# A change to a kernel

A Trainium2 kernel in Tile. Each change is traced through the code before it is run; then its result is given, and at the end why.

## The inputs

From the reference program:

~~~python
kernel_name = 'mk_seq_postln_d4_jaxref_r8_78e143'
~~~

The reference program's inputs, by name, type and shape:

~~~text
L0_attn_x: float32 [1, 1024, 256]
L0_attn_Wq: float32 [256, 2048]
L0_attn_Wk: float32 [256, 512]
L0_attn_Wv: float32 [256, 512]
L0_attn_Wo: float32 [2048, 256]
L0_attn_lam: float32 [16]
L0_ffn_Wr: float32 [256, 8]
L0_ffn_Wg: float32 [8, 256, 256]
L0_ffn_Wu: float32 [8, 256, 256]
L0_ffn_Wd: float32 [8, 256, 256]
L1_attn_Wq: float32 [256, 2048]
L1_attn_bq: float32 [2048]
L1_attn_Wk: float32 [256, 2048]
L1_attn_bk: float32 [2048]
L1_attn_Wv: float32 [256, 2048]
L1_attn_bv: float32 [2048]
L1_attn_Wo: float32 [2048, 256]
L1_attn_bo: float32 [256]
L1_ffn_w_gate_up: float32 [2048, 256]
L1_ffn_w_proj: float32 [256, 1024]
L2_attn_W_qkv: float32 [768, 256]
L2_attn_W_proj: float32 [256, 256]
L2_ffn_gate_W_packed: int32 [2048, 128]
L2_ffn_gate_scales: float32 [2048, 8]
L2_ffn_up_W_packed: int32 [2048, 128]
L2_ffn_up_scales: float32 [2048, 8]
L2_ffn_down_W_packed: int32 [256, 1024]
L2_ffn_down_scales: float32 [256, 64]
L3_attn_Wq: float32 [2048, 256]
L3_attn_Wk: float32 [512, 256]
L3_attn_Wv: float32 [512, 256]
L3_attn_Wo: float32 [256, 2048]
L3_attn_q_scale: float32 [128]
L3_attn_k_scale: float32 [128]
L3_ffn_router_w: float32 [64, 256]
L3_ffn_gate_up_proj: float32 [64, 128, 256]
L3_ffn_down_proj: float32 [64, 256, 64]
L3_ffn_shared_gate_w: float32 [64, 256]
L3_ffn_shared_up_w: float32 [64, 256]
L3_ffn_shared_down_w: float32 [256, 64]
L3_ffn_shared_expert_gate_w: float32 [1, 256]
~~~

## The kernel

This version passes the check below. Parts that the changes do not touch are left out, as marked.

~~~python
import math
from contextlib import ExitStack, contextmanager
import ml_dtypes
import numpy as np
import concourse.bass as bass
import concourse.tile as tile
from concourse import mybir
from concourse._compat import with_exitstack
from concourse.masks import make_causal_mask, make_identity
F32 = mybir.dt.float32
F32R = mybir.dt.float32r
BF16 = mybir.dt.bfloat16
# ... lines 13 to 17 left out
P = 128
T = 1024
NT = T // P
D = 256
NC = D // P
HALF = 512
PAD = 64
NEG = -1e30
LN_EPS = 1e-5
class Kit:
# ... lines 28 to 42 left out
    def scope(self, wide=2, **sizes):
        with ExitStack() as ctx:
            for n, b in sizes.items():
                self.pools[n] = ctx.enter_context(
                    self.tc.tile_pool(name=f"{n}_{self.count}", bufs=b, reuse_waits="tile")
# ... lines 48 to 58 left out
    def tile(self, pool, shape, dtype=F32, tag=None, bufs=None):
        self.count += 1
        tag = tag or pool
        return self.pools[pool].tile(
            list(shape), dtype, tag=tag, name=f"{tag}_{self.count}", bufs=bufs
        )
    def wide(self):
        return self.tile("wide", [P, 2 * HALF])
    def bank(self):
        return self.tile("bank", [P, HALF])
# ... lines 69 to 76 left out
    def constants(self):
# ... lines 78 to 99 left out
        self.xT = self.tile("state", [P, NC, PAD + T], tag="xT")
# ... lines 101 to 106 left out
        return self.tc.manual_schedule(engines={e.PE, e.Activation, e.DVE, e.Pool})
    def xcols(self, c, lo, n):
        return self.xT[:, c, PAD + lo : PAD + lo + n]
    def project(self, out, weight, lo, n):
        for c in range(NC):
            self.nc.tensor.matmul(
                out, lhsT=weight(c), rhs=self.xcols(c, lo, n), start=c == 0, stop=c == NC - 1
            )
    def project_rows(self, out, weight, lo, n=P):
        for c in range(NC):
            self.nc.tensor.matmul(
                out, lhsT=self.xcols(c, lo, n), rhs=weight(c), start=c == 0, stop=c == NC - 1
            )
    def transpose_two(self, t, split=False, parts=None):
        ps = self.bank()
        for c in range(NC):
            for i in range(2):
                at = (c * 2 + i) * P
                cols = slice(c, D, 2) if split else slice(c * P, (c + 1) * P)
# ... lines 126 to 128 left out
        ps = ps.rearrange("p (c n) -> p c n", c=NC)
# ... lines 130 to 133 left out
    def split2(self, x, high, low):
        self.nc.scalar.copy(high, x)
        self.nc.vector.tensor_tensor(low, x, high.bitcast(F32), ALU.subtract)
    def layernorm(self):
        for half in range(2):
# ... lines 139 to 141 left out
        tiles = range(4 * half, 4 * half + 4)
# ... lines 143 to 160 left out
    def exp_scores(self, scores, n, scale=None):
# ... lines 162 to 166 left out
        top, total, low = (st[:, i : i + 1] for i in range(3))
# ... lines 168 to 201 left out
    def ffn(self, chunks, count, hidden, beside=iter(())):
# ... lines 203 to 218 left out
    def add_ffn(self, acc, scale=None):
        nc = self.nc
        yT = [self.tile("p4", [P, T]) for _ in range(NC)]
        for half in range(2):
            cols = slice(half * HALF, (half + 1) * HALF)
# ... lines 224 to 242 left out
        for half in range(2):
# ... lines 244 to 259 left out
    def selector(self, n):
        t = self.tile("st", [3 * n, n], BF16, tag=f"select{n}", bufs=1)
        for i in range(3):
            cols = self.ident[: 3 * n, i * n : (i + 1) * n]
# ... lines 264 to 268 left out
class Pipe:
    def __init__(self, k):
        self.k, self.first, self.second, self.rest, self.queued = k, None, None, [], []
    def unit(self, query, key, blocks, pts, slot, scale=None):
# ... lines 273 to 275 left out
    def advance(self, new=None):
# ... lines 277 to 283 left out
        if self.second:
            probs, n, _, pts_, slot_ = self.second
            k.transpose_probs(probs, n // P, pts_, slot_)
        self.second = self.first
        self.first = None
# ... lines 289 to 300 left out
def window_masks(k):
# ... lines 302 to 304 left out
    for h in range(2):
        rows = slice(h * 64, h * 64 + 64)
        nc.gpsimd.memset(mask, 0.0)
        for first in range(2):
# ... lines 309 to 319 left out
    k.same = k.tile("mask", [P, P], BF16, tag="same")
    for h in (0, 64):
        rows = slice(h, h + 64)
# ... lines 323 to 326 left out
def attn0(k, a):
# ... lines 328 to 330 left out
    wk, wq, wo = [None] * 2, [None] * 4, [None] * 4
    def load_keys(i):
        wk[i] = k.weights(
            [P, NC, 512],
            a["L0_attn_Wk"][:, i * 512 : (i + 1) * 512].rearrange("(c p) f -> p c f", p=P),
        )
    def load(g):
        cols = slice(g * 512, (g + 1) * 512)
        wq[g] = k.weights(
            [P, NC, 512], a["L0_attn_Wq"][:, cols].rearrange("(c p) f -> p c f", p=P)
        )
# ... lines 342 to 348 left out
    wv = k.weights([P, NC, 512], a["L0_attn_Wv"].rearrange("(c p) f -> p c f", p=P))
    lam = k.tile("rope", [P, 4, 2], tag="lam", bufs=1)
    for pair in range(2):
# ... lines 352 to 359 left out
    def rotated(weight, half, first, second, scale):
        parts = []
# ... lines 362 to 378 left out
    keys, queries = {}, {}
    def operands(g, half):
        if half == 0:
            keys[g] = [k.tile("k", [P, PAD + T]) for _ in range(2)]
            for kt in keys[g]:
                nc.gpsimd.memset(kt[:, :PAD], 0.0)
        cols = slice(PAD + half * HALF, PAD + (half + 1) * HALF)
        yield from rotated(
            lambda i, c: wk[g // 2][:, c, (g % 2 * 2 + i) * P : (g % 2 * 2 + i + 1) * P],
            half, *(kt[:, cols].rearrange("p (b n) -> p b n", n=64) for kt in keys[g]), 0.125,
        )
        queries[g, half] = [k.tile("q", [P, 8, 2, 64]) for _ in range(2)]
        for pair in range(2):
            yield from rotated(
                lambda i, c: wq[g][:, c, (2 * pair + i) * P : (2 * pair + i + 1) * P],
                half, *(q[:, :, pair, :] for q in queries[g, half]), 1.0,
            )
    odd, even = [], []
    def make_values(t):
        vt = k.tile("v", [P, 512])
        ps = k.bank()
        k.project_rows(ps, lambda c: wv[:, c, :], t * P)
        nc.scalar.copy(vt, ps)
        odd.append(vt)
        vt = k.tile("v", [P, 512])
        if t == 0:
            nc.gpsimd.memset(vt[:64], 0.0)
        else:
            nc.sync.dma_start(out=vt[:64], in_=odd[t - 1][64:])
        nc.sync.dma_start(out=vt[64:], in_=odd[t][:64])
        even.append(vt)
    runs = [(g, half) for g in range(4) for half in range(2)]
    with k.in_order():
        for _ in operands(*runs[0]):
            pass
        units = [(g, t) for g in range(4) for t in range(NT)]
        ahead, made = iter(()), {}
        for i in range(len(units) + 3):
            ending = iter(())
            if i >= 3:
                g, t = units[i - 3]
                ending = attn0_values(k, t, g, made.pop(i - 3), (even, odd), wo[g])
            next(ending, None)
            if i - 1 in made:
                next(made[i - 1])
            if i < len(units):
                g, t = units[i]
                if t % 4 == 0:
                    for _ in ahead:
                        pass
                    at = i // 4 + 1
                    ahead = operands(*runs[at]) if at < len(runs) else iter(())
                    if t == 0 and 0 < g < 3:
                        load(g + 1)
                next(ahead, None)
                if g == 0:
                    make_values(t)
            next(ending, None)
            if i < len(units):
                made[i] = attn0_probs(k, t, g, queries[g, t // 4], keys[g], lam)
                next(made[i])
                if i % 2:
                    next(ahead, None)
            if i - 1 in made:
                made[i - 1] = next(made[i - 1])
            for _ in ending:
                pass
def attn0_probs(k, t, g, queries, keys, lam):
    nc = k.nc
    sc = k.wide()
    for r in range(2):
        rows = slice(r * 64, r * 64 + 64)
        mask = k.near_first if t == 0 else k.near
        nc.tensor.matmul(
            sc[:, r * HALF : (r + 1) * HALF].rearrange("p (f b n) -> p f b n", f=2, b=2),
            lhsT=k.same[rows], rhs=mask[rows].unsqueeze(1).to_broadcast([64, 2, 2, P]),
# ... lines 455 to 457 left out
    for f in range(2):
        for b in range(2):
            for r in range(2):
                rows = slice(r * 64, r * 64 + 64)
                nc.tensor.matmul(
                    sc[:, r, f, b, :],
                    lhsT=queries[f][rows, t % 4 * 2 + b].rearrange("p a n -> p (a n)"),
                    rhs=keys[f][rows, t * P + b * 64 : t * P + b * 64 + P],
# ... lines 466 to 473 left out
    for r in range(2):
        for f in range(2):
            for b in range(2):
                at = r * 4 + f * 2 + b
                nc.scalar.activation(
                    e[:, r, f, b, :], sc[:, r, f, b, :], AF.Exp, bias=top[:, at : at + 1],
                    accum_out=total[:, at : at + 1],
                )
    yield
    by = total.rearrange("p (r f b) -> p r f b", r=2, f=2)
# ... lines 484 to 490 left out
    for r in range(2):
        for b in range(2):
            nc.vector.scalar_tensor_tensor(
                diff[:, r, b, :], e[:, r, 1, b, :], factor[:, r, b : b + 1], e[:, r, 0, b, :],
                ALU.mult, ALU.add,
# ... lines 496 to 500 left out
    nc.vector.scalar_tensor_tensor(norm, by[:, :, 0, :], 1e-6, sums, ALU.mult, ALU.add)
# ... lines 502 to 506 left out
def attn0_values(k, t, g, four, values, wo):
    nc = k.nc
    ps = k.bank()
    for i in range(4):
        nc.tensor.transpose(ps[:, i * P : (i + 1) * P], four[:, i, :], k.ident)
    pt = k.tile("pt", [P, 2, 2, P])
    nc.scalar.copy(pt.rearrange("p r b n -> p (r b n)"), ps)
    yield
    out = k.bank()
    for b in range(2):
        nc.tensor.matmul(
            out[:, b * 256 : (b + 1) * 256].rearrange("p (r n) -> p r n", r=2),
            lhsT=values[b][t][:, g * P : (g + 1) * P], rhs=pt[:, :, b, :],
            start=True, stop=True,
        )
    oT = k.tile("ot", [P, 4, 2, 64])
    nc.scalar.copy(
# ... lines 524 to 540 left out
def ffn0(k, a):
    nc = k.nc
    blocks = 2 * T // P + 7
    gu = k.tile("gu", [P, 8, NC, 512])
    wd = k.tile("wd", [P, 8, NC, D])
    rows = k.tile("dram", [T, D], tag="moe_rows")
# ... lines 547 to 549 left out
    for tile_ in ternary_tiles[:2]:
        next(tile_)
    for half in range(2):
        nc.sync.dma_start(
            out=rows[half * HALF : (half + 1) * HALF, :].rearrange("(t p) d -> p t d", p=P),
            in_=k.x[:, 4 * half : 4 * half + 4, :],
        )
    for e in range(8):
        for i, n in enumerate(("L0_ffn_Wg", "L0_ffn_Wu")):
            nc.sync.dma_start(
                out=gu[:, e, :, i * D : (i + 1) * D], in_=a[n][e].rearrange("(c p) f -> p c f", p=P)
            )
        nc.sync.dma_start(out=wd[:, e], in_=a["L0_ffn_Wd"][e].rearrange("(c p) h -> p c h", p=P))
    def small(shape, dtype=F32):
        return k.tile("route", shape, dtype)
    before, all_ones = (k.tile("route", [P, P], BF16, tag=n, bufs=1) for n in ("before", "ones"))
# ... lines 566 to 570 left out
    count = k.tile("route", [P, P], I32, tag="count", bufs=1)
    nc.gpsimd.iota(count, pattern=[[1, P]], base=0, channel_multiplier=0)
    cols = k.tile("route", [P, P], tag="cols", bufs=1)
    nc.gpsimd.tensor_copy(cols, count)
    part = k.tile("route", [P, 1], I32, tag="part", bufs=1)
    nc.gpsimd.iota(part, pattern=[[1, 1]], base=0, channel_multiplier=1)
    place = k.tile("route", [P, 1], tag="place", bufs=1)
    nc.gpsimd.tensor_copy(place, part)
    ps = k.bank()[:, : NT * 8].rearrange("p (t e) -> p t e", t=NT)
    for t in range(NT):
        k.project_rows(ps[:, t, :], lambda c: wr[:, c, :], t * P)
# ... lines 582 to 587 left out
    chosen, mine = small([P, 2, NT]), k.tile("route", [P, 2, NT, 8], tag="mine", bufs=1)
    for i in range(2):
        nc.vector.tensor_copy(chosen[:, i, :], which[:, :, i])
    nc.vector.tensor_tensor(
        mine, cols[:, :8].unsqueeze(1).unsqueeze(1).to_broadcast([P, 2, NT, 8]),
# ... lines 593 to 596 left out
    nc.vector.tensor_tensor(taken[:, :NT, :], mine[:, 0], mine[:, 1], ALU.add)
# ... lines 598 to 608 left out
    nc.vector.tensor_scalar(number, rank[:, NT, :], 127.0, None, ALU.add)
    nc.vector.tensor_scalar(number, number, 7, None, ALU.logical_shift_right)
    sums = [small([P, 16]) for _ in range(4)]
# ... lines 612 to 614 left out
    for i, by in enumerate((1, 2, 4)):
        nc.vector.tensor_tensor(
            sums[i + 1][:, 8:], sums[i][:, 8:], sums[i][:, 8 - by : 16 - by], ALU.add
        )
    ends, starts = sums[3][:, 8:], sums[3][:, 7:15]
    at = k.tile("route", [P, NT, 8], tag="at", bufs=1)
    nc.vector.scalar_tensor_tensor(
        at, starts.unsqueeze(1).to_broadcast([P, NT, 8]), float(P), rank[:, :NT, :],
        ALU.mult, ALU.add,
    )
    nc.vector.tensor_tensor(
        mine, mine, at.unsqueeze(1).to_broadcast([P, 2, NT, 8]), ALU.mult
    )
    slot = small([P, 2 * NT])
    nc.vector.tensor_reduce(slot, mine.rearrange("p k t e -> p (k t) e"), axis=AX.X, op=ALU.add)
    slots = k.tile("route", [P, 2 * NT], I32, tag="slots", bufs=1)
# ... lines 631 to 634 left out
    is_column = k.tile("route", [P, 2 * NT, P], BF16, tag="is_column", bufs=1)
    is_block = k.tile("route", [P, 2, NT, 2, blocks], BF16, tag="is_block", bufs=1)
    nc.vector.tensor_tensor(
        is_column, cols.unsqueeze(1).to_broadcast([P, 2 * NT, P]),
        column.unsqueeze(2).to_broadcast([P, 2 * NT, P]), ALU.is_equal,
    )
    hit = k.tile("route", [P, 2, NT, blocks], tag="hit", bufs=1)
    nc.vector.tensor_tensor(
        hit.rearrange("p k t b -> p (k t) b"),
        cols[:, :blocks].unsqueeze(1).to_broadcast([P, 2 * NT, blocks]),
        block.unsqueeze(2).to_broadcast([P, 2 * NT, blocks]), ALU.is_equal,
    )
    nc.vector.tensor_scalar(is_block[:, :, :, 0, :], hit, place, None, ALU.mult)
    for i in range(2):
        nc.vector.tensor_tensor(
            is_block[:, i, :, 1, :], hit[:, i],
            cols[:, :NT].unsqueeze(2).to_broadcast([P, NT, blocks]), ALU.mult,
        )
    ps = k.bank()[:, : 2 * blocks].rearrange("p (i b) -> p i b", i=2)
# ... lines 654 to 658 left out
    low = small([P, blocks])
    nc.vector.tensor_copy(low, ps[:, 0, :])
    tokens = k.tile("route", [P, blocks], I32, tag="tokens", bufs=1)
    nc.vector.scalar_tensor_tensor(tokens, ps[:, 1, :], float(P), low, ALU.mult, ALU.add)
    passed = k.tile("route", [P, blocks, 7], tag="passed", bufs=1)
    nc.vector.tensor_tensor(
        passed, ends[:, :7].unsqueeze(1).to_broadcast([P, blocks, 7]),
        cols[:, :blocks].unsqueeze(2).to_broadcast([P, blocks, 7]), ALU.is_le,
    )
    expert = small([P, blocks])
    nc.vector.tensor_reduce(expert, passed, axis=AX.X, op=ALU.add)
    experts = k.tile("route", [P, blocks], I32, tag="experts", bufs=1)
    nc.vector.tensor_copy(experts, expert)
    prob = k.tile("route", [P, 2, NT], tag="prob", bufs=1)
    p1, p2 = prob[:, 0, :], prob[:, 1, :]
    nc.vector.tensor_tensor(p2, top[:, :, 1], top[:, :, 0], ALU.subtract)
    nc.scalar.activation(p2, p2, AF.Exp)
    nc.vector.tensor_scalar(p1, p2, 1.0, None, ALU.add)
# ... lines 677 to 684 left out
    for b in range(blocks):
        taken_rows[b] = k.tile("rows", [P, D])
        gather(taken_rows[b], rows, tokens[:, b : b + 1])
    def two_transposes(x):
        ps = k.bank()[:, :D]
# ... lines 690 to 692 left out
    def turned(b):
        xTs[b] = k.tile("xT", [P, NC, P])
        nc.vector.tensor_copy(xTs[b], two_transposes(taken_rows.pop(b)))
    def hidden(b):
        e = nc.tensor.value_load(experts[0:1, b : b + 1], min_val=0, max_val=7)
        ps, x = k.bank(), xTs.pop(b)
        for c in range(NC):
            nc.tensor.matmul(
                ps, lhsT=x[:, c, :], rhs=gu[:, bass.ds(e, 1), c, :],
# ... lines 702 to 707 left out
    def turned_hidden(b):
        e, h = hs.pop(b)
        hTs[b] = e, k.tile("hT", [P, NC, P])
        nc.scalar.copy(hTs[b][1], two_transposes(h))
    def down(b):
        e, h = hTs.pop(b)
        ps = k.bank()[:, :D]
        for c in range(NC):
            nc.tensor.matmul(
                ps, lhsT=h[:, c, :], rhs=wd[:, bass.ds(e, 1), c, :],
# ... lines 718 to 720 left out
        nc.scalar.copy(y, ps)
        nc.sync.dma_start(out=results[b * P : (b + 1) * P, :], in_=y)
    with k.in_order():
        turned(0)
        for b in range(blocks + 2):
# ... lines 726 to 733 left out
            tile_, late = divmod(b - 1, 2)
            if 0 <= tile_ < len(ternary_tiles):
                next(ternary_tiles[tile_], None)
                if not late and tile_ + 2 < len(ternary_tiles):
                    next(ternary_tiles[tile_ + 2])
    for t in range(NT):
        for i in range(2):
            y = k.tile("rows", [P, D])
            gather(y, results, slots[:, i * NT + t : i * NT + t + 1])
            nc.vector.scalar_tensor_tensor(
                k.x[:, t, :], y, prob[:, i, t : t + 1], k.x[:, t, :], ALU.mult, ALU.add
            )
def spread(k, select, combT, half):
    by = k.bank()[: select.shape[1]]
    k.nc.tensor.matmul(
        by, lhsT=select, rhs=combT[:, half * HALF : (half + 1) * HALF], start=True, stop=True
    )
    return by
def attn1(k, a):
# ... lines 753 to 757 left out
    wq, ws, queries, keys, values = [], {}, {}, {}, {}
    def load(g):
        cols = slice(g * 512, (g + 1) * 512)
        wk, wv = (
            k.weights([P, NC, 512], a[n][:, cols].rearrange("(c p) f -> p c f", p=P))
            for n in ("L1_attn_Wk", "L1_attn_Wv")
        )
        wo = k.weights([P, 4, D], a["L1_attn_Wo"][cols, :].rearrange("(h p) m -> p h m", p=P))
        bv = k.tile("bv", [P, 512])
        nc.sync.dma_start(out=bv, in_=a["L1_attn_bv"][cols].unsqueeze(0).to_broadcast([P, 512]))
        ws[g] = wk, wv, wo, bv
    for i in range(4):
        wq.append(
# ... lines 771 to 778 left out
    def make_queries(g, j):
        if j == 0:
            queries[g] = k.tile("q", [P, 4, T])
        ps = k.bank()[:, :256]
        k.project(ps, lambda c: wq[j // 4][:, c, (j % 4) * P : (j % 4 + 1) * P], g * 256, 256)
        nc.vector.tensor_scalar(
            queries[g].rearrange("p h (t j) -> p h t j", j=16)[:, :, :, j],
            ps.rearrange("p (h t) -> p h t", h=4), bq[:, j : j + 1], scale, ALU.add, ALU.mult,
        )
    def make_keys(g, h, half):
        if half == 0:
            keys[g, h] = k.tile("k", [P, T])
        ps, at = k.bank(), 4 * g + h
        k.project(ps, lambda c: ws[g][0][:, c, h * P : (h + 1) * P], half * HALF, HALF)
        nc.scalar.activation(
            keys[g, h][:, half * HALF : (half + 1) * HALF], ps, AF.Identity,
            bias=bk[:, at : at + 1],
        )
    def make_values(g, t):
        vt = values[g, t] = k.tile("v", [P, 512])
        ps = k.bank()
        k.project_rows(ps, lambda c: ws[g][1][:, c, :], t * P)
        nc.vector.tensor_tensor(vt, ps, ws[g][3], ALU.add)
    pieces = []
    for g in range(4):
        pieces += [(make_queries, g, j) for j in range(16)]
        pieces += [(make_keys, g, 0, 0)]
        pieces += [(make_values, g, t) for t in range(4)]
        pieces += [(make_keys, g, 0, 1)]
        pieces += [(make_keys, g, h, half) for h in (1, 2, 3) for half in range(2)]
        pieces += [(make_values, g, t) for t in range(4, 8)]
    done = set()
    def project_next():
        piece = pieces.pop(0)
        piece[0](*piece[1:])
        done.add(piece)
    def ensure(*piece):
        while piece not in done:
            project_next()
    units = [(g, h, half, s) for g in range(4) for h in range(4) for half in range(2) for s in range(4)]
# ... lines 819 to 832 left out
    def attend(g, h, half, pts):
        out = k.bank()
        for b in range(4 * half + 4):
            lo = max(0, b - 4 * half) * P
            nc.tensor.matmul(
                out[:, lo:], lhsT=values[g, b][:, h * P : (h + 1) * P],
# ... lines 839 to 842 left out
        oT = outs[g, h, half] = k.tile("ot", [P, HALF])
# ... lines 844 to 846 left out
    beside = ffn2_weights(k, a)
    with k.in_order():
        pipe = Pipe(k)
        for count, (g, h, half, s) in enumerate(units):
            if (h, half, s) == (0, 0, 1) and g < 3:
                load(g + 1)
            if s == 0:
                ensure(make_queries, g, 15)
                ensure(make_keys, g, h, half)
                pts = [k.tile("pt", [P, 4, HALF]) for _ in range(half + 1)]
            blocks = 4 * half + s + 1
            pipe.unit(
                queries[g][:, h, (blocks - 1) * P : blocks * P],
                lambda lo, n: keys[g, h][:, lo : lo + n], blocks, pts, s,
            )
            for _ in range(2):
# ... lines 863 to 865 left out
                if pieces[0][0] is make_values and pieces[0][2] >= 4 and g:
# ... lines 867 to 871 left out
            if s == 3:
                ensure(make_values, g, 4 * half + 3)
                pipe.then(attend(g, h, half, pts))
            for _ in range(2 if count % 4 == 3 else 1):
                next(beside, None)
        pipe.finish()
        for _ in beside:
            k.catch_up()
        k.catch_up()
def ternary(k, source, shape, out):
    nc = k.nc
    raw = k.tile("prep", shape, tag="raw", bufs=2)
# ... lines 884 to 886 left out
    size, sign, mean, over = (
        k.tile("prep", [P, HALF], BF16, tag=n, bufs=2) for n in ("size", "sign", "mean", "over")
# ... lines 889 to 892 left out
    ps = k.bank()
    nc.tensor.matmul(ps, lhsT=k.blocks, rhs=size, start=True, stop=True)
# ... lines 895 to 897 left out
    nc.vector.tensor_tensor(mean, mean, size, ALU.subtract)
    nc.vector.tensor_tensor(size, size, mean, ALU.add)
# ... lines 900 to 903 left out
def ffn1_weights(k, a):
    k.ternary = []
    for j in range(2):
        for n in ("gate", "up", "down"):
            k.ternary.append(k.tile("dram", [P, 2, HALF], BF16, tag=f"ternary_{n}{j}"))
            for i in range(2):
                out = k.ternary[-1][:, i, :]
                if n == "down":
                    at = (4 * j + 2 * i) * P
                    rows = a["L1_ffn_w_proj"][at : at + 2 * P, :]
                    rows = rows.rearrange("(n p) h -> p n h", p=P)
                    yield ternary(k, rows, [P, 2, D], out)
                else:
                    at = (j + (2 if n == "up" else 0)) * 512
                    rows = a["L1_ffn_w_gate_up"][i * P : (i + 1) * P, at : at + 512]
                    yield ternary(k, rows, [P, 512], out)
def ffn1(k, a):
    nc = k.nc
    tiles = [k.reload(t, F32R) for t in k.ternary]
    xs = [k.tile("parts", [P, NC, T], F32R) for _ in range(2)]
    for t in range(0, NT, 2):
        k.transpose_two(t, parts=xs)
    squares = k.tile("p4", [P, T])
    acc = [k.wide() for _ in range(NC)]
    def project(out, weight, lo):
        for c in range(NC):
            for i, part in enumerate(xs):
                nc.tensor.matmul(
                    out, lhsT=weight[:, c, :], rhs=part[:, c, lo : lo + HALF],
                    start=c == i == 0, stop=c == i == 1,
                )
    for i in range(8):
        gate, up, down = tiles[i // 4 * 3 : i // 4 * 3 + 3]
        cols = slice(i % 4 * P, (i % 4 + 1) * P)
        down = down.rearrange("p a (b h) -> p (a b) h", b=2)[:, i % 4, :]
        for half in range(2):
            g, u = k.bank(), k.bank()
            project(g, gate[:, :, cols], half * HALF)
            project(u, up[:, :, cols], half * HALF)
            s, h, square = (k.tile("t2", [P, HALF]) for _ in range(3))
            nc.scalar.activation(s, g, AF.Silu)
            nc.vector.tensor_tensor(h, s, u, ALU.mult)
            parts = [k.tile("t2", [P, HALF], F32R) for _ in range(2)]
            k.split2(h, *parts)
# ... lines 948 to 950 left out
            else:
                nc.scalar.activation(square, h, AF.Square)
                nc.gpsimd.tensor_tensor(total, total, square, ALU.add)
            for m in range(NC):
                for n, part in enumerate(parts):
                    nc.tensor.matmul(
                        acc[m][:, half * HALF : (half + 1) * HALF],
                        lhsT=down[:, m * P : (m + 1) * P], rhs=part,
                        start=i == n == 0, stop=i == 7 and n == 1,
                    )
    ps = k.bank()[:, :NT]
# ... lines 962 to 968 left out
def attn2(k, a):
    nc = k.nc
    wq, wk, wv = (
# ... lines 972 to 976 left out
    nc.vector.tensor_reduce(odd, k.ident[:, 1::2], axis=AX.X, op=ALU.add)
    nc.vector.tensor_scalar(sides, odd, -2.0, 1.0, ALU.mult, ALU.add)
    ones = []
    for pair in range(2):
        mark = k.tile("st", [P, 1])
        nc.vector.tensor_reduce(
            mark, k.ident.rearrange("p (h i) -> p h i", h=2)[:, :, 2 * pair : 2 * pair + 2],
            axis=AX.XY, op=ALU.add,
        )
        ones.append(k.tile("tops", [P, P], F32R, tag=f"ones{pair}", bufs=1))
        nc.vector.tensor_copy(ones[-1], mark.to_broadcast([P, P]))
    rows_of = []
    for shift, value in ((1, 1.0 / 16), (2, 1.0)):
        t = k.tile("tops", [P, 2 + HALF], F32R, tag=f"rows{shift}", bufs=1)
        nc.gpsimd.tensor_scalar(t[:, :2], k.ident[:, :2], 0.0, None, ALU.mult)
        for r in range(4):
            nc.gpsimd.tensor_scalar(
                t[:, 2:].rearrange("p (m r) -> p r m", r=4)[:, r, :], k.ident,
                value if r in (0, 2 // shift) else 0.0, None, ALU.mult,
            )
        rows_of.append((t, shift))
    pick = k.tile("const", [P, P], tag="pick")
    nc.gpsimd.tensor_copy(
        pick.rearrange("p (j i) -> p j i", i=32),
        k.ident[:, 16::32].unsqueeze(2).to_broadcast([P, 4, 32]),
    )
    tops = [k.tile("tops", [P, 4, P]) for _ in range(2)]
    for t in tops:
        nc.gpsimd.memset(t, 0.0)
    queries, keys = ([k.tile(n, [P, 2, T], F32R) for _ in range(4)] for n in "qk")
# ... lines 1007 to 1045 stand in the diff
        assert (ch, half) in ready
        for s in range(4):
            b = 4 * half + s
            for pair in range(2):
                to = top[:, s, 2 * pair :: 64]
                st = k.tile("st", [P, 2, 2]) if half else None
                for i, lo in enumerate((0, HALF)[: half + 1]):
                    n = min(HALF, (b + 1) * P - lo)
                    last = lo + n == (b + 1) * P
                    sc = k.wide().rearrange("p (h n) -> p h n", h=2)
                    for h in range(2):
                        nc.tensor.matmul(
                            sc[:, h, :n],
                            lhsT=queries[ch][rows(h, 64), pair, b * P : (b + 1) * P],
                            rhs=keys[ch][rows(h, 64), pair, lo : lo + n], start=True,
                            stop=not last, skip_group_check=True,
                        )
                    for h in range(2 if last else 0):
                        nc.tensor.matmul(
                            sc[:, h, n - P : n], lhsT=ident, rhs=causal, start=False, stop=True,
                            skip_group_check=True,
                        )
                    nc.vector.tensor_reduce(
                        st[:, i, :] if half else to, sc[:, :, :n], axis=AX.X, op=ALU.max,
                        negate=True,
                    )
                    if half and i:
                        nc.vector.tensor_tensor(to, st[:, 0, :], st[:, 1, :], ALU.min)
                    yield
# ... lines 1075 to 1085 stand in the diff
    def attend(ch, half, out):
# ... lines 1087 to 1095 stand in the diff
        for b in range(4 * half + 4):
            diag = b - 4 * half
            lo = max(0, diag) * P
            pt = k.tile("pt", [P, 4, HALF])
            for pair in range(2):
                sc = k.wide().rearrange("p (h n) -> p h n", h=2)
                for h in range(2):
                    nc.tensor.matmul(
                        sc[:, h, lo:], lhsT=keys[ch][rows(h, 64), pair, b * P : (b + 1) * P],
                        rhs=queries[ch][rows(h, 64), pair, half * HALF + lo : (half + 1) * HALF],
                        start=True, stop=False, skip_group_check=True,
                    )
                for h in range(2):
                    nc.tensor.matmul(
                        sc[:, h, lo:], lhsT=ones[pair][rows(h, 64), :],
                        rhs=found[ch, half][rows(h, 64), lo:], start=False, stop=True,
                        skip_group_check=True,
                    )
                two = pt[:, 2 * pair : 2 * pair + 2, :]
                nc.scalar.activation(two[:, :, lo:], sc[:, :, lo:], AF.Exp)
                if diag >= 0:
                    part = two[:, :, lo : lo + P]
                    nc.gpsimd.affine_select(
                        out=part, in_=part, compare_op=ALU.is_ge, fill=0.0, base=0,
# ... lines 1120 to 1122 left out
                if before:
                    apply(*before, pair)
            before = b, pt
        yield
        apply(*before, 1)
    def finish(ch, half, out, outs):
        sums = k.tile("ot", [P, HALF])
        nc.scalar.copy(sums, out)
        inv = k.tile("st", [P, 16], tag="inv", bufs=2)
        for j in range(4):
            nc.sync.dma_start(
                out=inv[rows(j), :],
                in_=sums[32 * j + 16 : 32 * j + 17, :].rearrange("p (c e) -> p c e", e=16),
            )
        for _ in range(4):
            yield
        nc.vector.reciprocal(inv, inv)
        for j in range(4):
            nc.sync.dma_start(
                out=sums[32 * j + 16 : 32 * j + 17, :].rearrange("p (c e) -> p c e", e=16),
                in_=inv[rows(j), :],
# ... lines 1144 to 1150 stand in the diff
        yield
        if ch < 3:
            return
        for s in range(4):
            project_out(half, s, outs)
            yield
        k.norm_half(half)
        yield
        for t in (0, 2):
            k.transpose_two(t, split=True)
            yield
    def project_out(half, s, outs):
        y = k.bank()[:, :D]
        for i in range(4):
            nc.tensor.matmul(
                y, lhsT=outs[i][:, s * P : (s + 1) * P], rhs=wo[:, i, :],
                start=i == 0, stop=i == 3,
            )
        k.add_rows(4 * half + s, y)
    def finish_last(out, outs):
        sums, inv = k.tile("ot", [P, HALF]), k.tile("ot", [P, HALF])
        outs.append(sums)
        nc.scalar.copy(sums, out)
        ps = k.bank()
        nc.tensor.matmul(ps, lhsT=pick, rhs=sums, start=True, stop=True)
        for s in range(4):
            cols = slice(s * P, (s + 1) * P)
            nc.vector.reciprocal(inv[:, cols], ps[:, cols])
            nc.vector.tensor_tensor(sums[:, cols], sums[:, cols], inv[:, cols], ALU.mult)
            project_out(1, s, outs)
        k.norm_half(1)
# ... lines 1182 to 1206 stand in the diff
                next(ahead)
            out = k.bank()
            for step, _ in enumerate(attend(ch, half, out)):
                next(ahead, None)
# ... lines 1211 to 1216 stand in the diff
                pass
            if (ch, half) != units[-1]:
                ending = finish(ch, half, out, outs[half])
                next(ending)
        finish_last(out, outs[1])
def dequantize(k, packed, scales, out):
    nc = k.nc
    for i in range(2):
        c = k.tile("prep", [P, HALF], I32, tag="c", bufs=1)
        v = k.tile("prep", [P, HALF], tag="v", bufs=1)
        def bits(mask):
            if i:
                nc.vector.tensor_scalar(
                    c, packed, 4, mask, ALU.logical_shift_right, ALU.bitwise_and
                )
            else:
# ... lines 1233 to 1235 left out
        nc.vector.tensor_scalar(v, c, 2.0, -8.0, ALU.mult, ALU.add)
        yield
        nc.vector.scalar_tensor_tensor(v, c, 2.0, v, ALU.subtract, ALU.max)
# ... lines 1239 to 1243 left out
        nc.vector.scalar_tensor_tensor(v, c, 4.0, v, ALU.subtract, ALU.mult)
# ... lines 1245 to 1248 left out
        k.later.append(scaled)
        yield
    yield
def ffn2_weights(k, a):
    nc = k.nc
    k.dequantized = []
    for j in range(4):
        cols = slice(j * 512, (j + 1) * 512)
        for n in ("gate", "up", "down"):
            packed = k.tile("prep", [P, HALF], I32, tag="packed", bufs=1)
            scales = k.tile("prep", [P, HALF], tag="scales", bufs=1)
            if n != "down":
                nc.sync.dma_start(out=packed, in_=a[f"L2_ffn_{n}_W_packed"][:, cols])
                nc.sync.dma_start(
                    out=scales,
                    in_=a[f"L2_ffn_{n}_scales"][:, cols].unsqueeze(1).to_broadcast([8, 16, 512]),
                )
            else:
# ... lines 1267 to 1272 left out
                for i in range(2):
                    rows = a["L2_ffn_down_scales"][(2 * j + i) * 8 : (2 * j + i + 1) * 8, :]
                    nc.sync.dma_start(
                        out=scales[:, i * D : (i + 1) * D],
                        in_=rows.unsqueeze(1).to_broadcast([8, 16, D]),
                    )
            out = k.tile("prep", [P, 2, HALF], tag="decoded", bufs=1)
            k.dequantized.append(k.tile("dram", [P, 2, HALF], tag=f"decoded_{n}{j}"))
            yield from dequantize(k, packed, scales, out)
            nc.sync.dma_start(out=k.dequantized[-1], in_=out)
def ffn2(k, a):
# ... lines 1284 to 1286 left out
    def chunks():
        for j in range(4):
            gate, up, down = (k.reload(t) for t in k.dequantized[3 * j : 3 * j + 3])
            down = down.rearrange("p i (n h) -> p i n h", n=2)
            for n in range(2):
                for i in range(2):
                    units = slice(n * 256 + i, (n + 1) * 256, 2)
                    yield (
                        P, lambda c, w=gate, s=units: w[:, c, s],
                        lambda c, w=up, s=units: w[:, c, s], down[:, i, n, :], None,
                    )
    def hidden(g, u, half, more):
        t, h = (k.tile("t2", [P, HALF]) for _ in range(2))
        nc.scalar.activation(t, g, AF.Square)
        nc.vector.tensor_scalar(t, t, 0.044715, 1.0, ALU.mult, ALU.add)
        nc.vector.tensor_tensor(t, g, t, ALU.mult)
        nc.scalar.activation(t, t, AF.Tanh, scale=0.7978845608028654)
        nc.vector.scalar_tensor_tensor(h, t, 1.0, g, ALU.add, ALU.mult)
# ... lines 1305 to 1307 left out
def attn3(k, a):
# ... lines 1309 to 1312 left out
    wk, wv = (
# ... lines 1314 to 1317 left out
    def load(g):
        cols = slice(g * 512, (g + 1) * 512)
        wq = k.weights(
            [P, NC, 512], a["L3_attn_Wq"][:, cols].rearrange("(c p) f -> p c f", p=P)
        )
        ws[g] = wq, k.weights(
            [P, 4, D], a["L3_attn_Wo"][cols, :].rearrange("(h p) m -> p h m", p=P)
# ... lines 1325 to 1328 left out
    raw, total, keys, values, queries, factors = {}, {}, {}, {}, {}, {}
    def make_rows(t):
        half = t // 4
        if t % 4 == 0:
            raw[half], total[half] = k.tile("raw", [P, 4, 512]), k.tile("st", [P, 16])
        ps = k.bank()
        k.project_rows(ps, lambda c: wk[:, c, :], t * P)
        rows = raw[half][:, t % 4, :]
        nc.vector.tensor_copy(rows, ps)
        waste = k.tile("t2", [P, P], tag="waste", bufs=2)
        for h in range(4):
            nc.scalar.activation(
                waste, rows[:, h * P : (h + 1) * P], AF.Square,
# ... lines 1342 to 1349 left out
    def make_keys(half, h):
        if half == 0:
            keys[h] = k.tile("k", [P, T])
        ps = k.bank()
# ... lines 1354 to 1357 left out
        nc.scalar.activation(
            keys[h][:, half * HALF : (half + 1) * HALF], ps, AF.Copy, scale=ks
        )
    def make_values(t):
        vt = values[t] = k.tile("v", [P, 512])
        ps = k.bank()
        k.project_rows(ps, lambda c: wv[:, c, :], t * P)
        nc.vector.tensor_copy(vt, ps)
    squares = {}
    def make_queries(g, half, h):
        qt = queries[g, half, h] = k.tile("q", [P, HALF])
        ps = k.bank()
        k.project(ps, lambda c: ws[g][0][:, c, h * P : (h + 1) * P], half * HALF, HALF)
# ... lines 1371 to 1373 left out
    def make_factors(g, half):
        ps = k.bank()
# ... lines 1376 to 1380 left out
        nc.scalar.copy(sums, ps)
        ps = k.bank()
# ... lines 1383 to 1388 left out
    pieces += [(make_values, t) for t in range(4)]
# ... lines 1390 to 1394 left out
    pieces += [(make_values, t) for t in range(4, 8)]
# ... lines 1396 to 1399 left out
        for half in range(2):
            pieces += [(make_queries, g, half, h) for h in range(4)] + [(make_factors, g, half)]
    done = set()
    def project_next():
        piece = pieces.pop(0)
        piece[0](*piece[1:])
        done.add(piece)
    def ensure(*piece):
        while piece not in done:
            project_next()
    def attend(g, b, pts):
        out = k.bank()
        for i in range(b + 1):
            nc.tensor.matmul(
                out, lhsT=values[i][:, g * P : (g + 1) * P], rhs=pts[i // 4][:, i % 4, :],
# ... lines 1415 to 1418 left out
        oT = k.tile("ot", [P, HALF])
# ... lines 1420 to 1422 left out
    with k.in_order():
        pipe = Pipe(k)
        count = 0
        for g in range(4):
            for b in range(NT):
# ... lines 1428 to 1430 left out
                pts = [k.tile("pt", [P, 4, HALF]) for _ in range(b // 4 + 1)]
                for h in range(4):
                    pipe.unit(
                        queries[g, b // 4, h][:, b % 4 * P : (b % 4 + 1) * P],
                        lambda lo, n: keys[g][:, lo : lo + n], b + 1, pts, h,
# ... lines 1436 to 1446 left out
def ffn3(k, a):
# ... lines 1448 to 1452 left out
    for t in range(NT):
        k.project_rows(logits[:, t, :], lambda c: wr[:, c, :], t * P)
    for t in range(NT):
        k.project_rows(gate[:, t : t + 1], lambda c: ws[:, c : c + 1], t * P)
    st = k.tile("st", [P, 3, NT])
    low, total, inv = (st[:, i, :] for i in range(3))
    probs, rest = (k.tile("t2", [P, NT, 64]) for _ in range(2))
    comb = k.tile("p4", [P, NT, 2, 33])
    shape = [P, NT, 64]
    nc.vector.tensor_reduce(low, logits, axis=AX.X, op=ALU.max, negate=True)
    nc.vector.tensor_tensor(probs, logits, low.unsqueeze(2).to_broadcast(shape), ALU.add)
    nc.scalar.activation(probs, probs, AF.Exp)
    nc.vector.tensor_reduce(total, probs, axis=AX.X, op=ALU.add)
# ... lines 1466 to 1471 left out
    nc.vector.tensor_tensor(probs, probs, rest, ALU.subtract)
    nc.vector.tensor_reduce(total, probs, axis=AX.X, op=ALU.add)
# ... lines 1474 to 1481 left out
    for group in range(2):
        parts = k.tile("p4", [P, NT, 3, 33])
        k.split3([parts[:, :, i, :] for i in range(3)], comb[:, :, group, :], [P, NT, 33])
        combT.append(k.transpose_comb(parts, 33))
    select = k.selector(33)
    def chunks():
        gu = wd = None
        for p in range(32):
            if p % 2 == 0:
                gu = k.weights(
# ... lines 1492 to 1496 left out
            if p % 4 == 0:
                wd = k.weights([P, 4, D], a["L3_ffn_down"][:, p * D : (p + 4) * D])
            at = (p % 2) * 256
            yield (
                P, lambda c, w=gu, s=slice(at, at + P): w[:, c, s],
                lambda c, w=gu, s=slice(at + P, at + 2 * P): w[:, c, s], wd[:, p % 4, :], p,
            )
        gu = k.weights([P, NC, P], a["L3_ffn_shared_gate_up"].rearrange("(c p) f -> p c f", p=P))
        wd = k.weights([64, D], a["L3_ffn_shared_down"])
        yield (64, lambda c: gu[:, c, :64], lambda c: gu[:, c, 64:], wd, 32)
    chosen = [None]
    def hidden(g, u, half, p):
        n = g.shape[0]
        group, at = (1, 32) if n == 64 else (p // 16, p % 16 * 2)
        if half == 0:
            chosen[0] = k.tile("t2", [99, n], BF16, tag="t1", bufs=4)
            nc.gpsimd.tensor_copy(
                chosen[0].rearrange("r (e u) -> r e u", u=64),
                select[:, at : at + n // 64].unsqueeze(2).to_broadcast([99, n // 64, 64]),
            )
        by = spread(k, chosen[0], combT[group], half)
        s, h = (k.tile("t2", [P, HALF])[:n] for _ in range(2))
        nc.scalar.activation(s, g, AF.Silu)
        nc.vector.tensor_tensor(h, s, u, ALU.mult)
        nc.vector.tensor_tensor(h, by, h, ALU.mult)
        return h
    k.add_ffn(k.ffn(chunks(), 33, hidden))
# ... lines 1524 to 1533 stand in the diff
}
@with_exitstack
def four_layers(ctx: ExitStack, tc: tile.TileContext, a, out):
    k = Kit(ctx, tc)
    nc = tc.nc
    nc.sync.dma_start(out=k.x, in_=a["L0_attn_x"].rearrange("(t p) d -> p t d", p=P))
    for stage in STAGES:
        with k.scope(**SCOPES[stage]):
            for t in () if stage in (ffn1, ffn2) else range(0, NT, 2):
                k.transpose_two(t)
            stage(k, a)
            if stage in (attn0, ffn0, attn1, attn3):
                k.layernorm()
    for half in range(2):
        nc.sync.dma_start(
            out=out[half * HALF : (half + 1) * HALF, :].rearrange("(t p) d -> p t d", p=P),
            in_=k.x[:, 4 * half : 4 * half + 4, :],
# ... lines 1551 to 1558 left out
def laid_out(inputs):
# ... lines 1560 to 1562 left out
    wq = a["L0_attn_Wq"].reshape(D, 8, 2, 2, 64)
    a["L0_attn_Wq"] = wq.transpose(0, 1, 3, 2, 4).reshape(D, 2048)
    wk = a["L0_attn_Wk"].reshape(D, 4, 2, 1, 64)
    a["L0_attn_Wk"] = np.broadcast_to(wk, (D, 4, 2, 2, 64)).reshape(D, 1024)
# ... lines 1567 to 1570 left out
    qkv = a.pop("L2_attn_W_qkv")
    for i, n in enumerate(("Wq", "Wk", "Wv")):
# ... lines 1573 to 1576 left out
    for n in ("gate", "up", "down"):
        for w in ("W_packed", "scales"):
            a[f"L2_ffn_{n}_{w}"] = a[f"L2_ffn_{n}_{w}"].T
# ... lines 1580 to 1585 left out
    gate_up = a.pop("L3_ffn_gate_up_proj").reshape(32, 2, 2, 64, D)
    a["L3_ffn_gate_up"] = gate_up.transpose(4, 0, 2, 1, 3).reshape(D, 64 * P)
    down = a.pop("L3_ffn_down_proj").reshape(32, 2, D, 64)
    a["L3_ffn_down"] = down.transpose(1, 3, 0, 2).reshape(P, 32 * D)
    a["L3_ffn_shared_gate_up"] = np.concatenate(
        [a.pop("L3_ffn_shared_gate_w"), a.pop("L3_ffn_shared_up_w")]
    ).T
    a["L3_ffn_shared_down"] = a.pop("L3_ffn_shared_down_w").T
# ... lines 1594 to 1608 left out
~~~

## The check

Each version is built for the chip and then run in the instruction-level simulator with its race detector on. The run must end, and the outputs must be finite and agree with the reference within bounds. A version can fail by a data race, a semaphore race, a deadlock, NaN or inf, wrong values, a read of memory that it has not written, or a refusal by the build. The simulator fills memory that was never written with NaN and refuses most reads of bytes that still belong to an earlier tile. Tile gives a tile its slot at its first write; tiles of one tag take their slots in the order in which the code first writes them, while other ready work may be reordered; a deadlock over slots is found when the kernel is built.

## Change 1, to the kernel above

~~~diff
--- before.py
+++ after.py
@@ -1007,39 +1007,67 @@
     ident, causal = (k.tile("tops", [P, P], BF16, tag=n, bufs=1) for n in ("ident_b", "causal_b"))
     nc.gpsimd.tensor_copy(ident, k.ident)
     nc.gpsimd.tensor_copy(causal, k.causal)
-    values, found, ready = [], {}, set()
-    def operands(c, half, engines):
-        cols = slice(half * HALF, (half + 1) * HALF)
-        ps = k.wide().rearrange("p (i n) -> p i n", i=2)
-        for i, w in enumerate((wq, wk)):
-            k.project(ps[:, i, :], lambda j: w[:, j, c * P : (c + 1) * P], half * HALF, HALF)
-        parts = [k.tile("parts", [P, 2, HALF], F32R) for _ in range(2)]
-        k.split2(ps, *parts)
-        yield
-        for i in range(2):
-            for n, to in enumerate((queries, keys)):
-                ps = k.wide().rearrange("p (i n) -> p i n", i=2)
-                t, shift = rows_of[n]
-                for pair in range(2):
-                    for part in range(2):
-                        at = 2 + (2 * i + pair) * P - part * shift
-                        nc.tensor.matmul(
-                            ps[:, pair, :], lhsT=t[:, at : at + P],
-                            rhs=parts[part][:, n, :], start=part == 0, stop=part == 1,
-                        )
-                to = to[2 * c + i][:, :, cols]
-                (engines[n].copy if engines[n] is nc.scalar else engines[n].tensor_copy)(to, ps)
-                if n:
-                    ready.add((2 * c + i, half))
+    found, ready = {}, set()
+    projected, parts, placed, whole = {}, {}, {}, set()
+    def project(*what):
+        n, c, half = what
+        projected[what] = k.bank()
+        k.project(
+            projected[what], lambda i: (wq, wk)[n][:, i, c * P : (c + 1) * P], half * HALF, HALF
+        )
+    def split_high(*what):
+        parts[what] = [k.tile("parts", [P, HALF], F32R) for _ in range(2)]
+        nc.scalar.copy(parts[what][0], projected[what])
+    def split_low(*what):
+        high, low = parts[what]
+        nc.vector.tensor_tensor(low, projected.pop(what), high.bitcast(F32), ALU.subtract)
+        whole.add(what)
+    def place(n, ch, half):
+        assert (n, ch // 2, half) in whole
+        (t, shift), (c, i) = rows_of[n], divmod(ch, 2)
+        ps = placed[n, ch, half] = k.wide().rearrange("p (i n) -> p i n", i=2)
+        for pair in range(2):
+            for part in range(2):
+                at = 2 + (2 * i + pair) * P - part * shift
+                nc.tensor.matmul(
+                    ps[:, pair, :], lhsT=t[:, at : at + P], rhs=parts[n, c, half][part],
+                    start=part == 0, stop=part == 1,
+                )
+    def take(copy, n, ch, half):
+        copy(
+            (queries, keys)[n][ch][:, :, half * HALF : (half + 1) * HALF],
+            placed.pop((n, ch, half)),
+        )
+        if n:
+            ready.add((ch, half))
+    def projections(half):
+        for c in range(2):
+            for n in range(2):
+                for step in (project, split_high, split_low):
+                    step(n, c, half)
+                    yield
+    def placements(*units):
+        for ch, half in units:
+            for n in range(2):
+                while (n, ch // 2, half) not in whole:
+                    yield
+                place(n, ch, half)
                 yield
-    def make_values(t):
-        vt = k.tile("v", [P, 16, 32])
-        nc.gpsimd.memset(vt[:, :, 16:], 0.0)
-        nc.gpsimd.memset(vt[:, :, 16:17], 1.0)
-        ps = k.bank()[:, :D]
-        k.project_rows(ps, lambda c: wv[:, c, :], t * P)
-        nc.vector.tensor_copy(vt[:, :, :16], ps.rearrange("p (h d) -> p h d", d=16))
-        values.append(vt.rearrange("p h d -> p (h d)"))
+                take(nc.scalar.copy, n, ch, half)
+    values = [k.tile("v", [P, 4, 16, 32]) for _ in range(2)]
+    for v in values:
+        nc.gpsimd.memset(v[:, :, :, 16:], 0.0)
+        nc.gpsimd.memset(v[:, :, :, 16:17], 1.0)
+    def value_rows(half):
+        for t in (0, 2):
+            ps = k.bank().rearrange("p (t f) -> p t f", t=2)
+            for i in range(2):
+                k.project_rows(ps[:, i, :], lambda c: wv[:, c, :], (4 * half + t + i) * P)
+            yield
+            nc.scalar.copy(
+                values[half][:, t : t + 2, :, :16], ps.rearrange("p t (h d) -> p t h d", d=16)
+            )
+            yield
     def rows(j, n=32):
         return slice(n * j, n * j + n)
     def maxima(ch, half, top):
@@ -1075,11 +1103,11 @@
         both = top.rearrange("p s (h i) -> p s h i", h=2)
         for pair in range(2):
             nc.vector.tensor_copy(both[:, :, :, 2 * pair + 1], both[:, :, :, 2 * pair])
-        ps = k.bank()
+        ps = k.wide()[:, :HALF]
         for s in range(4):
             nc.tensor.transpose(ps[:, s * P : (s + 1) * P], top[:, s, :], k.ident)
-        high = k.tile("parts", [P, HALF], F32R, tag="high", bufs=2)
-        tall = k.tile("parts", [P, HALF], F32R, tag="tall", bufs=3)
+        high = k.tile("parts", [P, HALF], F32R, tag="high", bufs=1)
+        tall = k.tile("parts", [P, HALF], F32R, tag="tall", bufs=2)
         nc.scalar.activation(high, ps, AF.Copy, scale=sides)
         nc.vector.scalar_tensor_tensor(tall, ps, odd, high.bitcast(F32), ALU.mult, ALU.add)
         found[ch, half] = tall
@@ -1087,9 +1115,9 @@
         def apply(b, pt, part):
             cols = slice(max(0, b - 4 * half, 2 * part) * P, (part + 1) * 256)
             for j in range(4 if cols.start < cols.stop else 0):
-                at = (4 * ch + j) * 32
                 nc.tensor.matmul(
-                    out[rows(j), cols], lhsT=values[b][:, at : at + 32], rhs=pt[:, j, cols],
+                    out[rows(j), cols], lhsT=values[b // 4][:, b % 4, 4 * ch + j, :],
+                    rhs=pt[:, j, cols],
                     start=b == part == 0, stop=b == 4 * half + 3, skip_group_check=True,
                 )
         before = None
@@ -1144,7 +1172,7 @@
             )
         for _ in range(4):
             yield
-        ps = k.bank()
+        ps = k.wide()[:, :HALF]
         nc.tensor.matmul(ps, lhsT=pick, rhs=sums, start=True, stop=True)
         nc.vector.tensor_tensor(sums, sums, ps, ALU.mult)
         outs.append(sums)
@@ -1182,25 +1210,46 @@
     def in_turn(*steps):
         for step in steps:
             yield from step
-    def all_values(half):
-        for t in range(4):
-            make_values(4 * half + t)
-            yield
     with k.in_order():
-        first = in_turn(*(operands(c, 0, (nc.scalar, nc.vector)) for c in range(2)))
-        beside = in_turn(
-            first, *(operands(c, 1, (nc.scalar, nc.scalar)) for c in range(2)), all_values(1)
-        )
-        next(beside)
-        for _ in all_values(0):
-            pass
-        for _ in range(2):
-            next(beside)
         units = [(ch, half) for half in range(2) for ch in range(4)]
         ahead = in_turn(*(maxima(*u, tops[i % 2]) for i, u in enumerate(units)))
-        for step in range(11):
+        def maxima_steps(n):
+            for _ in range(n):
+                next(ahead)
+        first_values = value_rows(0)
+        project(0, 0, 0)
+        project(1, 0, 0)
+        split_high(0, 0, 0)
+        split_low(0, 0, 0)
+        split_high(1, 0, 0)
+        place(0, 0, 0)
+        split_low(1, 0, 0)
+        take(nc.scalar.copy, 0, 0, 0)
+        next(first_values)
+        place(1, 0, 0)
+        take(nc.vector.tensor_copy, 1, 0, 0)
+        for _ in range(3):
+            next(first_values)
+        maxima_steps(2)
+        project(0, 1, 0)
+        maxima_steps(2)
+        project(1, 1, 0)
+        split_high(0, 1, 0)
+        maxima_steps(1)
+        split_low(0, 1, 0)
+        place(0, 1, 0)
+        take(nc.scalar.copy, 0, 1, 0)
+        split_high(1, 1, 0)
+        maxima_steps(1)
+        split_low(1, 1, 0)
+        place(1, 1, 0)
+        take(nc.scalar.copy, 1, 1, 0)
+        maxima_steps(2)
+        placing = placements((2, 0), (3, 0), *((ch, 1) for ch in range(4)))
+        beside = in_turn(projections(1), value_rows(1))
+        for _ in range(3):
+            next(placing)
             next(ahead)
-            next(beside)
         outs, ending = {0: [], 1: []}, iter(())
         for ch, half in units:
             while (ch, half) not in found:
@@ -1211,6 +1260,8 @@
                 if half == 0 and step == 3:
                     next(ahead, None)
                 if step % 2:
+                    next(placing, None)
+                if (ch, half, step) > (0, 0, 1) or half:
                     next(beside, None)
                 next(ending, None)
             for _ in ending:
@@ -1524,10 +1575,10 @@
 STAGES = (attn0, ffn0, attn1, ffn1, attn2, ffn2, attn3, ffn3)
 SCOPES = {
     attn0: dict(wide=2, mask=1, rope=1, k=4, v=16, q=4, t=4, e=3, diff=4, pt=3, ot=3),
-    ffn0: dict(wide=0, gu=1, wd=1, route=8, rows=16, xT=3, s=3, h=3, hT=3, y=4, prep=1),
+    ffn0: dict(wide=0, gu=1, wd=1, route=8, rows=6, xT=3, s=3, h=3, hT=3, y=4, prep=1),
     attn1: dict(q=2, k=5, v=12, pt=3, p4=3, ot=8, bv=1, prep=1),
     ffn1: dict(p4=4, t2=15, parts=2),
-    attn2: dict(wide=3, q=4, k=4, v=8, pt=3, ot=6, tops=2, parts=2),
+    attn2: dict(wide=3, q=4, k=4, v=2, pt=3, ot=6, tops=2, parts=6),
     ffn2: dict(p4=3, t2=8),
     attn3: dict(q=12, k=4, v=8, pt=4, p4=3, ot=3, t2=4, raw=2),
     ffn3: dict(p4=4, t2=8),
~~~

### Trace

1. Hunks in order.
- `values, found, ready`, `operands`, `make_values` go; in come `project`/`split_high`/`split_low` (bank, "parts" tiles [P,512]), `place`/`take` (wide), the generators `projections`, `placements`, `value_rows`, and two `v` tiles [P,4,16,32].
- `maxima` tail: `ps` moves from bank to wide; `high` bufs 2 to 1, `tall` 3 to 2.
- `apply` indexes `values[b // 4][:, b % 4, 4 * ch + j, :]`.
- `finish`: `ps` moves to wide.
- The prologue is unrolled by hand; `placing` and `beside` are stepped in the main loop.
- SCOPES: ffn0 rows 16 to 6; attn2 v 8 to 2, parts 2 to 6.

2. Space. `v` was 8 x 2 KiB and is 2 x 8 KiB. The parts pool was 2 x 4 + 2 x 2 + 3 x 2 = 18 KiB and is 6 x 2 + 1 x 2 + 2 x 2 = 18 KiB. Rows in ffn0 shrink by 10 KiB. No growth.

3. Who writes each `values` byte? Pool memsets columns 16..31 to 0, then column 16 to 1, for both tiles. `value_rows` copies `[:, t : t + 2, :, :16]` for t = 0, 2, so all four rows are covered. Two groups share one bank, 256 columns each; the second group's start clears the bits, not the data, as the Trainium skill's PSUM page states, and the first group has already ended. `apply` reads 32 contiguous columns of row b % 4, which matches the old `at` slice.

4. Legality. `split_high` copies PSUM to F32R on ScalarE and `split_low` subtracts on VectorE with one PSUM input, as `split2` does. Pool touches only SBUF. `place` writes pair 0 and pair 1 into the two separate banks of a wide tile, each with its own start. `finish` and the tail use the first bank of a wide tile.

5. Prologue names. `project(0,0,0)`, `project(1,0,0)`, both splits of (0,0,0), then `place(0,0,0)`: `whole` holds (0,0,0). `split_low(1,0,0)` precedes `place(1,0,0)`, and `take` adds ready (0,0) before `maxima_steps(2)`. `place(0,1,0)` has ch=1, so c=0, i=1, already whole; `place(1,1,0)` likewise. The maxima steps sum to 2+2+1+1+2 = 8, exactly the 4 x 2 yields of (0,0). The next `next(ahead)` runs the tail and asserts (1,0), which `take(nc.scalar.copy, 1, 1, 0)` added.

6. Placing. Three nexts: place q(2,0); take it and place k(2,0); take that (ready (2,0)) and place q(3,0). `ahead` then stands at yield 3 of (1,0). Lines 1120 to 1122 are left out; the loop's shape suggests one yield per pair plus a last one, 9 steps for half 0 and 17 for half 1.
Unit (0,0): step 1 places k(3,0); step 3 takes it, ready (3,0). Step 4 enters (2,0), ready. `beside` starts at step 2: project (0,0,1), split_low at 4, so placing at step 5 places q(0,1). At step 7 (1,0,1) is not whole yet, because placing precedes `beside`; the generator yields and waits.
Unit (1,0): k(0,1) at step 1, q(1,1) at step 3, k(1,1) at step 5, q(2,1) at step 7. `maxima` (3,0) begins at step 3, ready.
Unit (2,0): `maxima` (0,1) begins at step 1; ready (0,1) came at unit (1,0) step 3. k(3,1) is taken at step 7, long before (3,1) is needed. The assertions hold.

7. Does `beside` finish values[1] in time? It has 12 + 4 nexts. Unit (0,0) gives steps 2..8, 7; unit (1,0) gives 9. That makes 16, all before attend (0,1).

8. Parts slots: 6, three pairs. Can a fourth pair wait on a reader emitted later? (1,1,0) needs (0,0,0), last read by `place(0,1,0)`, emitted before `split_high(1,1,0)`. (0,0,1) needs (1,0,0), freed by `place(1,1,0)`. (1,0,1) needs (0,1,0), freed by q(3,0) in the prologue. (0,1,1) needs (1,1,0), freed by k(3,0) in unit (0,0) step 1. (1,1,1) needs (0,0,1), last read by placing q(1,1) at unit (1,0) step 3; its `split_high` is `beside` in that same step, after placing. It is the tightest case, and every freeing read is emitted earlier.

9. Wide slots: 3. Across steps only one `placed` tile stays unread, since `placements` takes before placing again. Every other wide (scores, tail, finish) has its readers emitted in the same step. Two slots rotate, so PE never waits on a reader that is behind it.

10. Bank slots: wide takes 6 of 8 banks, so at most 2 remain; the pool line is left out. Prologue: at most two projected tiles, both read before the first `value_rows`; after values, `project(0,1,0)` and `project(1,1,0)` hold two until the splits. Main loop: `out` plus one of projected or values, and each is read before the next is asked for. Across units, `next(ending)` emits the copy of the old `out` before the new `out` is written. Would `project_out` or `transpose_two` inside `finish(3, 0)` collide with a held projection? They run in unit (0,1), after `beside` ended in unit (1,0). Moving the tail's and finish's `ps` to wide removes the former third claimant.

11. Tall: 2 slots. Tail (2,0) comes at unit (1,0) step 3 and needs (0,0)'s tall, whose attend is wholly emitted. Tail (3,0) at unit (2,0) step 1 needs (1,0)'s. Tail (0,1): 10 nexts per unit reach it at unit (3,0) step 6, needing (2,0)'s. Tail (1,1) falls at unit (0,1) step 13, (2,1) at (1,1) step 12, (3,1) at (2,1) step 11; each needs the tall of a finished unit. `high` is read only by the `scalar_tensor_tensor` that follows it.

12. xT: half 0 columns are rewritten by `transpose_two` in `finish(3, 0)`; every half 0 projection and value read was emitted in the prologue, and Tile orders the WAR.

13. ffn0 rows: 23 gathers, then 16. Gather b now waits for `turned(b - 6)` instead of b - 16. `turned(b)` needs only its own rows tile, so the chain advances; 7 gathers waited on slots before as well. Whether Pool work of `ternary` lies between is in left-out lines; the in-order block orders its own instructions, and the gathers stand before it.

14. Weighing: no unwritten read, no cyclic slot wait, no out-of-range index found. The riskiest new access is `split_high(1,1,1)` reusing the parts of (0,0,1), closed by `next(placing, None)` standing before `next(beside, None)` at step 3. Residual doubt is the ffn0 gather ring and the unseen yield. The forecast is a pass.

Verdict before the run: it passes the check (chance of passing: 80 in 100).

### Result

The version passed the check.

## Why change 1 passed

A near version deadlocked:

~~~text
DeadlockException: Deadlock detected!
Tile w_2542_10605 (needed by I-10606, InstDMACopy from kernel.py::75) is waiting for a slot of tag 'w' of pool 'w' (bufs=10); all of that tag's slots are held by w_2047_8169, w_2048_8171, w_2049_8173, w_2050_8175, w_2472_10337, w_2473_10339, w_2474_10341, w_2507_10471, w_2508_10473, w_2509_10475.
Tile bank_2127_8477 (needed by I-8478, InstMatmult from kernel.py::1108) is waiting for a slot of tag 'bank' of pool 'bank_2042' (bufs=2); all of that tag's slots are held by bank_2109_8385, bank_2119_8433.
If the tiles on a line above must be live at the same time, raise bufs= for their tag or give some of them another tag.
[cut]
~~~

From that version to this one:

~~~diff
--- before.py
+++ after.py
@@ -1104,5 +1104,5 @@
         for pair in range(2):
             nc.vector.tensor_copy(both[:, :, :, 2 * pair + 1], both[:, :, :, 2 * pair])
-        ps = k.bank()
+        ps = k.wide()[:, :HALF]
         for s in range(4):
             nc.tensor.transpose(ps[:, s * P : (s + 1) * P], top[:, s, :], k.ident)
@@ -1173,5 +1173,5 @@
         for _ in range(4):
             yield
-        ps = k.bank()
+        ps = k.wide()[:, :HALF]
         nc.tensor.matmul(ps, lhsT=pick, rhs=sums, start=True, stop=True)
         nc.vector.tensor_tensor(sums, sums, ps, ALU.mult)
~~~

Decided by a rule from the code and the message: a bank slot frees only when the readers of its tile have run, and `with k.in_order()` keeps the code order of each engine that it lists. The bank tag has `bufs=2`.

The tight place is unit (0,0), step 4. `out` holds one bank until its attend ends. `project(0, 0, 1)` took the other at step 2; `split_high` read it at step 3, and `split_low` follows at step 4, after `next(ahead, None)`. That `next(ahead, None)` runs the tail of `maxima` for (1,0). In the near version it asks for a third bank, so its transposes wait on TensorE ahead of the matmuls that finish `out`, and `split_low` stands on VectorE behind the tail's `scalar_tensor_tensor`, which reads those transposes.

Counting `k.tile` calls confirms this. With `out` as bank_2109, nine tiles lead to the projection at bank_2119, and the tail's tile comes out as bank_2127, all three as printed. The wait on tag `w` is likely a consequence.

`ps = k.wide()[:, :HALF]` removes the third claim: wide has three slots, with at most one placed tile unread across steps. The same line in `finish` takes away another third claim, though not one shown to deadlock. At unit (1,0), step 7, `next(beside, None)` has just projected values when `next(ending, None)` asks for `ps`; those values are copied only at step 8. That copy is on ScalarE, where no printed instruction ahead of it needs that `ps`, and that half alone was not run.

On a chip. No chip run of this version is shown, and a pass in the simulator leaves that open.

The trace in hindsight. The forecast was right. Step 10 decided it: `out` plus one projected or values bank fill the two slots, and moving both `ps` tiles to wide removes "the former third claimant". It gave no step at which the three would meet; steps 6 and 7, with the yields of `finish`, supply the numbers, unit (0,0) step 4 and unit (1,0) steps 3 and 7.

Step 14 named the `parts` reuse as riskiest; that check holds, but the near run broke on banks.

Step 6 rested on left-out lines for the yields of `attend`; the printed bank names fit one yield per pair. The pool size in step 10 was inferred, and the message prints `bufs=2`. The pass settles the open doubt over the six-slot ffn0 rows ring as far as the build and simulator go.

To carry over. When projections are interleaved as generators into an in-order loop, count at each step the PSUM tiles whose last reader comes later in code order, including the long-lived output, against the tag's slots before another tile of that tag is written.
